# A change to a kernel

A Trainium2 kernel in Tile for eight cores. Each change is traced through the code before it is run; then its result is given, and at the end why.

## The inputs

From the reference program:

~~~python
kernel_name = 'mk_prb_d1_jaxref_r4_7d77a6'
~~~

The reference program's inputs, by name, type and shape, before any split over the cores:

~~~text
L0_attn_queries: bfloat16 [4, 1024, 256]
L0_attn_Wq: bfloat16 [256, 1024]
L0_attn_Wkv: bfloat16 [256, 2048]
L0_attn_Wout: bfloat16 [1024, 256]
L0_attn_bout: bfloat16 [256]
L0_ffn_w_gate: bfloat16 [704, 256]
L0_ffn_w_up: bfloat16 [704, 256]
L0_ffn_w_down: bfloat16 [256, 704]
~~~

## The kernel

This version passes the check below. Parts that the changes do not touch are left out, as marked.

~~~python
import numpy as np
from concourse import bass, mybir
from concourse.libnrt import (
    PhysicalAddress,
    get_dma_mask_from_physical,
    logical_to_physical_core_id,
)
from concourse.masks import make_identity
BF = mybir.dt.bfloat16
F32 = mybir.dt.float32
ALU = mybir.AluOpType
ACT = mybir.ActivationFunctionType
AX = mybir.AxisListType
ENG = mybir.EngineType
NTOK = 1024
HALF = 512
NP = 4
NKT = 8
RN22 = float(2.0**22)
SIXTH = float((1.0 + 2.0**-21) / 6.0)
GUARD_MID = float(127 << 23)
GUARD_DEV = float(96 << 23)
T0 = 17.5
def input_shard_spec():
    return {
        "L0_attn_queries": (("core_a", "core_b"), None, None),
        "L0_ffn_w_gate": (("core_a", "core_b", "hbm"), None),
        "L0_ffn_w_up": (("core_a", "core_b", "hbm"), None),
        "L0_ffn_w_down": (("core_a", "core_b", "hbm"), None),
    }
def _rope_tables():
    inv = 1.0 / 10000.0 ** (np.arange(0, 32, 2, dtype=np.float32) / np.float32(32))
    ang = np.arange(NTOK, dtype=np.float32)[:, None] * inv[None, :].astype(np.float32)
    cos, sin = np.cos(ang).astype(np.float32), np.sin(ang).astype(np.float32)
    c = np.ones((64, NTOK), np.float32)
    s = np.zeros((64, NTOK), np.float32)
    c[0:32:2], c[1:32:2] = cos.T, cos.T
    s[0:32:2], s[1:32:2] = -sin.T, sin.T
    tab = np.stack([np.concatenate([c, c]), np.concatenate([s, s])], axis=1)
    return tab
class Op:
    def __init__(self, eng, cost, fn, deps=(), bg=None, lat=0.2, ring=None):
        self.eng, self.cost, self.fn, self.deps, self.bg, self.lat, self.ring = eng, cost, fn, list(deps), bg, lat, ring
        self.costs = eng if isinstance(eng, dict) else {"DVE": cost, "ACT": cost - 0.1} if eng == "any" else {eng: cost}
        self.end = None
        self.after = []
        self.readers = []
class Planner:
    def __init__(self, t0, rings):
        self.t = {e: t0 for e in ("PE", "DVE", "ACT", "Pool", "SP")}
        self.rings = {k: [[] for _ in range(n)] for k, n in rings.items()}
        self.fill, self.smm, self.pend = [], [], []
    def add(self, *a, **k):
        op = Op(*a, **k)
        (self.smm if op.ring == "s" else self.fill if op.eng == "PE" else self.pend).append(op)
        return op
    def ready(self, op, eng):
        t = self.t[eng]
        for d in op.deps:
            if d.end is None:
                return None
            t = max(t, d.end + (d.lat if d.eng_used != eng or eng != "PE" else 0))
        if op.ring:
            for d in self.rings[op.ring][0]:
# ... lines 65 to 70 left out
    def emit(self, op, eng, start):
        if op.ring:
            r = self.rings[op.ring]
            r.pop(0)
            r.append(op.readers)
        op.eng_used = eng
        op.end = start + op.costs[eng]
        self.t[eng] = op.end
        op.fn(eng)
    def pick(self, eng):
        best = None
        bgs = None
        for op in self.pend:
            if eng not in op.costs:
                continue
            t = self.ready(op, eng)
            if t is None:
                continue
            if len(op.costs) > 1:
                t += 0.25 if eng == "ACT" else op.costs[eng] - min(op.costs.values())
            if op.bg is None:
                if best is None or t < best[0]:
                    best = (t, op)
            else:
                key = (max(t, self.t[eng] + 0.05), op.bg)
                if bgs is None or key < bgs[0]:
# ... lines 97 to 100 left out
    def pick_pe(self):
        c = None
        for i, op in enumerate(self.fill[: self.window]):
            t = self.ready(op, "PE")
            if t is not None and (c is None or t + self.skip * i < c[2]):
                c = (t, op, t + self.skip * i)
        if self.smm:
            t = self.ready(self.smm[0], "PE")
            if t is not None and (c is None or t <= c[0] + self.s_bias):
                return t, self.smm[0]
        return c and c[:2]
    def run(self):
        while self.fill or self.smm or self.pend:
            c = []
            p = self.pick_pe()
            if p:
                c.append((p[0], 1, "PE", p[1]))
            for i, e in enumerate(("DVE", "ACT", "Pool", "SP")):
                p = self.pick(e)
                if p:
                    c.append((p[0], 2 + i, e, p[1]))
            t, _, eng, op = min(c, key=lambda x: x[:2])
            if op.ring == "s":
                self.smm.remove(op)
                self.emit(op, eng, t + (0 if self.last_s else 0.2))
                self.last_s = True
            else:
                (self.fill if eng == "PE" else self.pend).remove(op)
                if eng == "PE":
                    self.last_s = False
                self.emit(op, eng, t)
def kernel(tc, ins, outs):
    nc = tc.nc
    x_in = ins["L0_attn_queries"]
    wq_in, wkv_in = ins["L0_attn_Wq"], ins["L0_attn_Wkv"]
    wo_in, bo_in = ins["L0_attn_Wout"], ins["L0_attn_bout"]
    wg_in, wu_in, wd_in = ins["L0_ffn_w_gate"], ins["L0_ffn_w_up"], ins["L0_ffn_w_down"]
    out = outs[0]
    groups = [list(range(8))]
    import ml_dtypes
    table = nc.inline_tensor(_rope_tables().astype(ml_dtypes.bfloat16), name="rope_table")
# ... lines 142 to 144 left out
    with ExitStack() as es:
        const = es.enter_context(tc.sbuf_pool(name="const", bufs=1))
# ... lines 147 to 151 left out
        dram = es.enter_context(tc.tile_pool(name="dram", bufs=1, space=bass.MemoryType.DRAM))
        psS = es.enter_context(tc.psum_pool(name="psS", bufs=3))
        psM = es.enter_context(tc.psum_pool(name="psM", bufs=2))
        xt = const.tile([128, 8, 256], BF, name="xt")
        wq = const.tile([128, 2, 512], BF, name="wq")
        wk = const.tile([128, 2, 512], BF, name="wk")
        wv = const.tile([128, 2, 512], BF, name="wv")
        tab = const.tile([128, 2, NTOK], BF, name="tab")
        wf = const.tile([128, 3, 176], BF, name="wf")
        bo = const.tile([128, 256], BF, name="bo")
        wo = const.tile([128, 2, 4, 256], BF, name="wo")
        def load_x(eng, t, n, sel):
            eng.dma_start(
                out=xt[:, t : t + n, :],
                in_=x_in[0, bass.ds(sel * HALF + (t % 4) * 128, n * 128), :].rearrange("(t p) d -> p t d", p=128),
            )
        wcols = lambda w, o: w[:, bass.ds(hh * 512 + o, 512)].rearrange("(c p) n -> p c n", p=128)
        with tc.manual_schedule(engines={ENG.SP, ENG.Activation}):
            load_x(nc.sync, 0, 2, oth)
# ... lines 171 to 173 left out
            load_x(nc.scalar, 4, 4, hh)
            nc.sync.dma_start(out=tab[:, :, 0:512], in_=table[:, :, bass.ds(oth * HALF, HALF)])
            nc.scalar.dma_start(out=wv[:], in_=wcols(wkv_in, 1024))
            nc.sync.dma_start(out=tab[:, :, 512:1024], in_=table[:, :, bass.ds(hh * HALF, HALF)])
            for i, w in enumerate((wg_in, wu_in, wd_in)):
                nc.sync.dma_start(out=wf[:, i, :], in_=w[:, :].flatten().rearrange("(p f) -> p f", p=128))
            nc.sync.dma_start(out=bo[:], in_=bo_in[None, :].broadcast_to((128, 256)))
            nc.sync.dma_start(out=wo[:, 0], in_=wo_in[bass.ds(hh * 512, 512), :].rearrange("(c p) n -> p c n", p=128))
            nc.sync.dma_start(out=wo[:, 1], in_=wo_in[bass.ds(oth * 512, 512), :].rearrange("(c p) n -> p c n", p=128))
            zeros = const.tile([128, 512], BF, name="zeros")
            nc.vector.memset(zeros[:], 0.0)
            eps = const.tile([128, 1], F32, name="eps")
            nc.vector.memset(eps[:], 1e-5)
            warm = const.tile([128, 1], F32, name="warm")
            nc.scalar.activation(out=warm[:], in_=eps[:], func=ACT.Sqrt)
        ident = const.tile([128, 128], BF, name="ident")
        make_identity(nc, ident[:])
        V = const.tile([128, NKT, 8, 65], BF, name="V")
        nc.gpsimd.memset(V[:, :, :, 64:65], 1.0)
        ones = const.tile([128, 1], BF, name="ones")
        nc.gpsimd.memset(ones[:], 1.0)
        wqs = const.tile([128, 2, 128], BF, name="wqs")
        wks = const.tile([128, 2, 128], BF, name="wks")
        def swap_cols(eng, dst, src):
            a, b_ = (t.rearrange("p c (n two) -> p c n two", two=2) for t in (src, dst))
            for j in range(2):
                eng.tensor_copy(out=b_[:, :, :, j], in_=a[:, :, :, 1 - j])
        swap_cols(nc.gpsimd, wks[:], wk[:, :, 0:128])
        swap_cols(nc.gpsimd, wqs[:], wq[:, :, 0:128])
        mv = const.tile([128, 8, 2], F32, name="mv")
        rstd = const.tile([128, 8], F32, name="rstd")
        nb = const.tile([128, 8], F32, name="nb")
        xn = const.tile([128, 8, 256], BF, name="xn")
        xnT = const.tile([128, 2, NTOK], BF, name="xnT")
        def ln_stats(ts):
            sts = []
            for t in ts:
                sts.append(small.tile([128, 6], F32, name=f"st{t % 4}"))
                nc.vector.bn_stats(out=sts[-1][:], in_=xt[:, t, :])
            for t, st in zip(ts, sts):
                nc.vector.bn_aggr(out=mv[:, t, :], in_=st[:])
        def ln_rstd(b, neg):
            bs = slice(b * 4, b * 4 + 4)
            sd = small.tile([128, 4], F32, name="sd")
            nc.scalar.activation(out=sd[:], in_=mv[:, bs, 1], func=ACT.Sqrt, bias=eps[:])
            nc.vector.reciprocal(out=rstd[:, bs], in_=sd[:])
            if neg:
                nc.vector.scalar_tensor_tensor(out=nb[:, bs], in0=mv[:, bs, 0], scalar=-1.0, in1=rstd[:, bs], op0=ALU.mult, op1=ALU.mult)
        def ln_xn(t, eng):
            if eng is nc.scalar:
                nc.scalar.activation(out=xn[:, t, :], in_=xt[:, t, :], func=ACT.Identity, scale=rstd[:, t : t + 1], bias=nb[:, t : t + 1])
            else:
                eng.tensor_scalar(
                    out=xn[:, t, :], in0=xt[:, t, :], scalar1=mv[:, t, 0:1], scalar2=rstd[:, t : t + 1],
                    op0=ALU.subtract, op1=ALU.mult,
                )
        def job_xT(tp, act):
            ps = psM.tile([128, 2, 2, 128], BF, name="m", tag="m")
            for i in range(2):
                for c in range(2):
                    nc.tensor.transpose(out=ps[:, c, i, :], in_=xn[:, tp * 2 + i, c * 128 : c * 128 + 128], identity=ident[:])
            (nc.scalar.copy if act else nc.vector.tensor_copy)(
                out=xnT[:, :, tp * 256 : tp * 256 + 256], in_=ps[:].rearrange("p c i q -> p c (i q)")
            )
        pl = Planner(T0, {"m": 2, "s": 3})
        pl.window, pl.s_bias, pl.skip, pl.last_s = 8, 0.1, 0.1, False
        add = pl.add
        E = {"DVE": nc.vector, "ACT": nc.scalar, "Pool": nc.gpsimd, "SP": nc.sync}
        def copy(eng, out, in_):
            (nc.scalar.copy if eng == "ACT" else nc.vector.tensor_copy)(out=out, in_=in_)
        def mtile(shape, dt):
            return psM.tile(shape, dt, name="m", tag="m")
        QT = const.tile([128, NP, NTOK], BF, name="QT")
        KT = const.tile([128, NP, NTOK], BF, name="KT")
        done = {}
        def proj(ps, w, sl):
            for c in range(2):
                nc.tensor.matmul(ps, lhsT=w[:, c, :], rhs=xnT[:, c, sl], start=c == 0, stop=c == 1)
        def qk0(name, w, ws, dst, qb, deps):
            sl = slice(qb * 512, qb * 512 + 512)
            d = {}
            def mm(i, m):
                def f(_):
                    d["ps", i] = mtile([128, 512], F32)
                    proj(d["ps", i][:], m, sl)
                return f
            def t1(_):
                d["t1"] = rope.tile([128, 512], BF, name="t1")
                nc.vector.tensor_tensor(out=d["t1"][:], in0=d["ps", 0][:], in1=tab[:, 0, sl], op=ALU.mult)
            def ev(eng):
                d["t2"] = rope.tile([128, 512], BF, name="t2")
                copy(eng, d["t2"][:], d["ps", 1][:])
            def t2(_):
                nc.vector.tensor_tensor(out=d["t2"][:], in0=d["t2"][:], in1=tab[:, 1, sl], op=ALU.mult)
            def ad(_):
                nc.vector.tensor_tensor(out=dst[:, 0, sl], in0=d["t1"][:], in1=d["t2"][:], op=ALU.add)
# ... lines 270 to 276 left out
        def qk(name, w, dst, p, qb, due):
            sl = slice(qb * 512, qb * 512 + 512)
            d = {}
            def mm(_):
                d["ps"] = mtile([128, 512], F32)
                proj(d["ps"][:], w[:, :, p * 128 : p * 128 + 128], sl)
            def ev(eng):
                d["raw"] = rope.tile([128, 512], BF, name="raw")
                copy(eng, d["raw"][:], d["ps"][:])
            def sw(_):
                d["sw"] = rope.tile([128, 512], BF, name="sw")
                r2, s2 = (t[:].rearrange("(n two) f -> n two f", two=2) for t in (d["raw"], d["sw"]))
                for j in range(2):
                    nc.sync.dma_start(out=s2[:, j, :], in_=r2[:, 1 - j, :])
            def t1(eng):
                E[eng].tensor_tensor(out=dst[:, p, sl], in0=d["raw"][:], in1=tab[:, 0, sl], op=ALU.mult)
            def t2(eng):
                E[eng].tensor_tensor(out=d["sw"][:], in0=d["sw"][:], in1=tab[:, 1, sl], op=ALU.mult)
            def ad(eng):
                E[eng].tensor_tensor(out=dst[:, p, sl], in0=dst[:, p, sl], in1=d["sw"][:], op=ALU.add)
# ... lines 297 to 306 left out
        def ringdep(k):
            return list(rings[k][0])
        def used(k, ops):
            rings[k] = rings[k][1:] + [ops]
        def v(kt):
            d = {}
            def mm(_):
                d["ps"] = mtile([128, 512], F32)
                for c in range(2):
                    nc.tensor.matmul(d["ps"][:], lhsT=xnT[:, c, kt * 128 : kt * 128 + 128], rhs=wv[:, c, :], start=c == 0, stop=c == 1)
            def ev(eng):
                copy(eng, V[:, kt, :, 0:64], d["ps"][:].rearrange("p (h d) -> p h d", d=64))
            a = add("PE", 0.5, mm, [xTop[kt // 2]], ring="m")
            a.readers = [add("any", 0.58, ev, [a])]
            done["V", kt] = a.readers[0]
        def xT(tp):
            d = {}
            def mm(_):
                d["ps"] = mtile([128, 2, 2, 128], BF)
                for i in range(2):
                    for c in range(2):
                        nc.tensor.transpose(out=d["ps"][:, c, i, :], in_=xn[:, tp * 2 + i, c * 128 : c * 128 + 128], identity=ident[:])
            def ev(eng):
                copy(eng, xnT[:, :, tp * 256 : tp * 256 + 256], d["ps"][:].rearrange("p c i q -> p c (i q)"))
            a = add("PE", 0.3, mm, [xnop[tp * 2], xnop[tp * 2 + 1]], ring="m")
            xTop[tp] = add("any", 0.4, ev, [a])
            a.readers = [xTop[tp]]
        def quant(src, dst, n, deps, due):
            nb_ = n // 16
            P = 128
# ... lines 337 to 339 left out
            def f1(_):
                d["am"] = small.tile([P, nb_], F32, name="q_am")
                nc.vector.tensor_reduce(out=d["am"][:], in_=blk(src()), axis=AX.X, op=ALU.max, apply_absolute_value=True)
            def f2(_):
                d["sc"] = small.tile([P, nb_], F32, name="q_sc")
                nc.vector.tensor_scalar(out=d["sc"][:], in0=d["am"][:], scalar1=SIXTH, scalar2=1e-12, op0=ALU.mult, op1=ALU.max)
            def f3(_):
                d["rs"] = small.tile([P, nb_], F32, name="q_rs")
                nc.vector.reciprocal(out=d["rs"][:], in_=d["sc"][:])
            def f4(eng):
                d["v"] = ffn.tile([P, n], F32, name="q_v")
                E[eng].tensor_tensor(out=blk(d["v"][:]), in0=blk(src()), in1=rsb(d["rs"]), op=ALU.mult)
            def f5(eng):
                d["c"] = ffn.tile([P, n], F32, name="q_c")
                if eng == "ACT":
                    nc.scalar.activation(out=d["c"][:], in_=d["v"][:], func=ACT.Abs)
                    return
                nc.vector.tensor_scalar(
                    out=d["c"][:].bitcast(mybir.dt.int32), in0=d["v"][:].bitcast(mybir.dt.int32), scalar1=0x7FFFFFFF,
                    scalar2=None, op0=ALU.bitwise_and,
                )
            def f6(_):
                nc.vector.tensor_scalar(out=d["c"][:], in0=d["c"][:], scalar1=1.0, scalar2=RN22, op0=ALU.max, op1=ALU.mult)
            def f7(_):
                nc.gpsimd.tensor_tensor(out=d["v"][:], in0=d["v"][:], in1=d["c"][:], op=ALU.add)
            def f8(_):
                nc.gpsimd.tensor_tensor(out=d["v"][:], in0=d["v"][:], in1=d["c"][:], op=ALU.subtract)
            def f9(eng):
                E[eng].tensor_tensor(out=blk(dst()), in0=blk(d["v"][:]), in1=rsb(d["sc"]), op=ALU.mult)
# ... lines 369 to 382 left out
        wqd = const.tile([128, 528], BF, name="wqd")
        wdr = dram.tile([3, 22528], BF, name="wdr")
        wrow = const.tile([88, 2, 256], BF, name="wrow")
        wdrow = const.tile([32, 768], BF, name="wdrow")
        nc.gpsimd.memset(wdrow[:, 704:768], 0.0)
        wmine = const.tile([128, 544], BF, name="wmine")
        wall = const.tile([128, 8, 544], BF, name="wall")
        def ffn_weights(deps, due):
            o = quant(lambda: wf[:].rearrange("p a b -> p (a b)"), lambda: wqd[:], 528, deps, due)
            d = {}
            def bounce(_):
                nc.sync.dma_start(out=wdr[:, :].rearrange("a (p f) -> p a f", p=128), in_=wqd[:].rearrange("p (a f) -> p a f", a=3))
                nc.sync.dma_start(out=wrow[:], in_=wdr[0:2, :].rearrange("a (p f) -> p a f", p=88))
                nc.sync.dma_start(out=wdrow[:, 0:704], in_=wdr[2, :].rearrange("(p f) -> p f", p=32))
            def mm(_):
                ps = d["ps"] = mtile([128, 1024], BF)
                for i in range(2):
                    for c in range(2):
                        o_ = (i * 2 + c) * 88
                        nc.tensor.transpose(out=ps[:, o_ : o_ + 88], in_=wrow[:, i, c * 128 : c * 128 + 128], identity=ident[0:88, 0:88])
                for c in range(6):
                    o_ = 352 + c * 32
                    nc.tensor.transpose(out=ps[:, o_ : o_ + 32], in_=wdrow[:, c * 128 : c * 128 + 128], identity=ident[0:32, 0:32])
            def ev(eng):
                copy(eng, wmine[:], d["ps"][:, 0:544])
            def send(_):
                with tc.collective(replica_groups=groups, shared_outs=[wall[:]], sems=1) as cc:
                    (recv,) = cc.sems
                    inc = cc.remote_dma_broadcast_einops(wall[:], wmine[:], remote_sem=recv, repeat="R p f -> S p R f")
                    cc.wait_inc(recv, inc, acquire=[wall[:]])
            o = add("SP", 0.3, bounce, [o], lat=5.5)
            done["wrow"] = o
            def finish():
                a = add("PE", 0.5, mm, [done["wrow"]], ring="m")
                e = add("any", 0.5, ev, [a])
                a.readers = [e]
                done["wall"] = add("Pool", 0.3, send, [e], lat=5.0)
            return finish
        blocks = [(p, 0, 512) for p in range(NP)] + [(p, 512, 256) for p in range(NP)] + [(p, 768, 256) for p in range(NP)]
        OTX = const.tile([128, NP * 512 + 32], BF, name="OTX")
        ORX = const.tile([128, NP * 512 + 32], BF, name="ORX")
        split = lambda t: t[:, 0 : NP * 512].rearrange("p (a q) -> p a q", a=NP)
        RC = [const.tile([128, 32], F32, name=f"RC{q}") for q in range(2)]
        OT = [split(OTX), const.tile([128, NP, 512], BF, name="OT1")]
        OR = split(ORX)
        PT, On, pvop, exps = {}, {}, {}, {"all": []}
        def scores(i):
# ... lines 430 to 432 left out
            for u in range(NKT // per):
                d = {}
                def mm(_, u=u, d=d):
                    s = d["s"] = psS.tile([128, 2, 512], F32, name="s")
                    for j in range(per):
                        kt = u * per + j
                        for h in range(2):
                            r = slice(h * 64, h * 64 + 64)
                            nc.tensor.matmul(
                                s[:, h, j * nq : j * nq + nq], lhsT=KT[r, p, kt * 128 : kt * 128 + 128], rhs=QT[r, p, q0 : q0 + nq],
                                start=True, stop=True, tile_position=(h * 64, 0),
                            )
                def ex(_, u=u, d=d):
                    if u == 0:
                        PT[blk] = ptp.tile([128, NKT, 2, 512], BF, name="PT")
                    nc.scalar.activation(out=PT[blk][:, u], in_=d["s"][:], func=ACT.Exp, scale=0.125)
                deps = [done["K", p, (u * per) // 4], done["Q", p, q0 // 512]]
                a = add("PE", 0.28, mm, deps, ring="s")
                e = add("ACT", 0.91, ex, [a] + (pvop[i - 2] if u == 0 and i >= 2 else []))
                a.readers = [e]
                e.after = exps["all"][-1:]
                exps["all"].append(e)
                exps[i, u] = e
        def pv_mm(ps, blk, h, qt, kt, start, stop):
            p, q0, nq = blk
            per = 512 // nq
            o = (kt % per) * nq + qt * 128
            nc.tensor.matmul(ps, lhsT=PT[blk][:, kt // per, h, o : o + 128], rhs=V[:, kt, 2 * p + h, :], start=start, stop=stop)
        def pv(i):
# ... lines 462 to 466 left out
            nops = []
            banks = [[0], [1]] if n == 4 else [[0, 1]]
            for heads in banks:
                nh = len(heads)
                d = {}
                groups_ = [(h, qt) for h in heads for qt in range(n)]
                def mm(_, g=0, d=d, groups_=groups_, heads=heads, nh=nh):
                    if g == 0:
                        d["ps"] = mtile([128, nh, n, 65], F32)
                    h, qt = groups_[g]
                    for kt in range(NKT):
                        pv_mm(d["ps"][:, h - heads[0], qt, :], blk, h, qt, kt, kt == 0, kt == NKT - 1)
                def nrm(_, d=d, heads=heads, nh=nh):
                    ps = d["ps"]
                    if blk not in On:
                        On[blk] = small.tile([128, 4, 128], BF, name="On")
                    rec = RC[qb][:].rearrange("p (a h t) -> p a h t", a=NP, h=2)[:, p, heads[0] : heads[0] + nh, o : o + n]
                    nc.vector.reciprocal(out=rec, in_=ps[:, :, :, 64])
                    nc.vector.tensor_tensor(
                        out=On[blk][:, 0:n, heads[0] * 64 : heads[0] * 64 + nh * 64].rearrange("p t (h d) -> p h t d", h=nh),
                        in0=ps[:, :, :, 0:64], in1=rec.unsqueeze(3).broadcast_to((128, nh, n, 64)), op=ALU.mult,
                    )
                first = None
                for g in range(4):
                    f = lambda e_, g=g, mm=mm: mm(e_, g)
                    deps = ([exps[i, u] for u in range(8 * nq // 512)] + [done["V", kt] for kt in range(NKT)]) if g == 0 else [last]
                    last = add("PE", 0.3, f, deps, ring="m" if g == 0 else None)
                    first = first or last
                    pvop[i].append(last)
                nop = add("DVE", 0.5, nrm, [last])
                first.readers = [nop]
                nops.append(nop)
            d2 = {}
            def tr(_):
                d2["ps"] = mtile([128, 512], BF)
                for qt in range(n):
                    nc.tensor.transpose(out=d2["ps"][:, qt * 128 : qt * 128 + 128], in_=On[blk][:, qt, :], identity=ident[:])
            def ev(eng):
                copy(eng, OT[qb][:, p, q0 % 512 : q0 % 512 + nq], d2["ps"][:, 0:nq])
            def finish():
                a = add("PE", 0.07 * n, tr, nops, ring="m")
                e = add("any", 0.1 + 0.07 * n, ev, [a])
                a.readers = [e]
                done["OT", i] = e
            return finish
        def exchange():
            def cp(_):
                nc.vector.tensor_copy(out=OTX[:, NP * 512 :], in_=RC[0][:])
            def send(_):
                with tc.collective(replica_groups=groups, shared_outs=[ORX[:]], sems=2) as cc:
                    recv, passed = cc.sems
                    met = cc.remote_sem_update_broadcast(passed).ins
                    for arm in tc.SwitchCoreId([ENG.Pool], n=512):
                        rank = arm.logical % 8
                        lp = arm.logical - rank + (rank ^ 1)
                        pd = logical_to_physical_core_id(lp, arm.node_id_4, trn_type="TRN2")
                        mask = get_dma_mask_from_physical(arm.pa.phys, pd)
                        pa = PhysicalAddress.from_phys(pd)
                        cc.remote_dma_fused([
                            bass.RemoteDMATransfer(
                                dma_engine_mask=mask, srcs=[OTX[:]],
                                dsts=[bass.Dst(ORX[:], rid=pa.rid, pnc=pa.pnc, write_sem=recv.sem)],
                                alu_op=bass.HOSTGEN_ALU_COPY,
                            )
                        ])
                    cc.wait_inc(recv, 16, acquire=[ORX[:]])
                    cc.wait_inc(passed, met.remote_sem_inc(), acquire=[ORX[:]])
            o = add("DVE", 0.1, cp, [done["OT", 3]])
            done["OR"] = add("Pool", 0.3, send, [o], lat=5.0)
        xq = const.tile([128, 4, 256], BF, name="xq")
        xqT = const.tile([128, 2, 512], BF, name="xqT")
        acc = const.tile([128, 4, 256], F32, name="acc")
        hq = [const.tile([128, 768], BF, name=f"hq{t}") for t in range(2)]
        for t in range(2):
            nc.gpsimd.memset(hq[t][:, 704:768], 0.0)
        hT = const.tile([128, 2, 6, 128], BF, name="hT")
        def xquant(tp, due):
            d = {}
            def f(i):
                def g(eng):
                    if i == 0:
                        d["x"] = ffn.tile([128, 2, 256], F32, name="xnf")
                    t = 4 + tp * 2 + i
                    if eng == "ACT":
                        nc.scalar.activation(out=d["x"][:, i, :], in_=xt[:, t, :], func=ACT.Identity, scale=rstd[:, t : t + 1], bias=nb[:, t : t + 1])
                        return
                    nc.vector.tensor_scalar(
                        out=d["x"][:, i, :], in0=xt[:, t, :], scalar1=mv[:, t, 0:1], scalar2=rstd[:, t : t + 1],
                        op0=ALU.subtract, op1=ALU.mult,
                    )
                return g
            def ac(i):
                def g(_):
                    t = tp * 2 + i
                    nc.gpsimd.tensor_tensor(out=acc[:, t, :], in0=xt[:, 4 + t, :], in1=bo[:], op=ALU.add)
                return g
            a0 = add("DVE", 0.33, f(0), [done["K", 0, 1]], bg=due)
# ... lines 564 to 568 left out
            d2 = {}
            def mm(_):
                d2["ps"] = mtile([128, 2, 2, 128], BF)
                for i in range(2):
                    for c in range(2):
                        nc.tensor.transpose(out=d2["ps"][:, c, i, :], in_=xq[:, tp * 2 + i, c * 128 : c * 128 + 128], identity=ident[:])
            def ev(eng):
                copy(eng, xqT[:, :, tp * 256 : tp * 256 + 256], d2["ps"][:].rearrange("p c i q -> p c (i q)"))
            def finish():
                a = add("PE", 0.3, mm, [o], ring="m")
                a.readers = [add("any", 0.4, ev, [a])]
                done["xqT", tp] = a.readers[0]
            return finish
        hf = {}
        def gu(t, j):
            d = {}
            def mm(name, off):
                def f(_):
                    ps = d[name] = mtile([128, 352], F32)
                    for c in range(2):
                        nc.tensor.matmul(
                            ps[:], lhsT=xqT[:, c, t * 128 : t * 128 + 128],
                            rhs=wall[:, j * 4 : j * 4 + 4, off + c * 88 : off + c * 88 + 88], start=c == 0, stop=c == 1,
                        )
                return f
            def th(_):
                d["th"] = ffn.tile([128, 352], F32, name="th")
                nc.scalar.activation(out=d["th"][:], in_=d["g"][:], func=ACT.Tanh, scale=0.5)
            def ha(_):
                d["ha"] = ffn.tile([128, 352], F32, name="ha")
                nc.vector.scalar_tensor_tensor(out=d["ha"][:], in0=d["th"][:], scalar=1.0, in1=d["g"][:], op0=ALU.add, op1=ALU.mult)
            def hm(_):
                if j == 0:
                    hf[t] = ffn.tile([128, 704], F32, name="hf")
                nc.vector.scalar_tensor_tensor(
                    out=hf[t][:, j * 352 : j * 352 + 352], in0=d["ha"][:], scalar=0.5, in1=d["u"][:], op0=ALU.mult, op1=ALU.mult
                )
            a = add("PE", 0.34, mm("g", 0), [done["wall"], done["xqT", t // 2]], ring="m")
            b_ = add("PE", 0.34, mm("u", 176), [a], ring="m")
            o1 = add("ACT", 0.36, th, [a])
            o2 = add("DVE", 0.44, ha, [o1])
            o3 = add("DVE", 0.44, hm, [o2, b_] + (ringdep("hf") if j == 0 else []))
            a.readers, b_.readers = [o2], [o3]
            done["hf", t, j] = o3
        rings["hf"] = [[]] * 2
        def hquant(t, due):
            done["hq", t] = quant(lambda: hf[t][:], lambda: hq[t % 2][:, 0:704], 704,
                                  [done["hf", t, 0], done["hf", t, 1]] + ([done["hT", t - 2]] if t >= 2 else []), due)
            used("hf", [done["hq", t]])
        def htr(t):
            d = {}
            def mm(_):
                d["ps"] = mtile([128, 6, 128], BF)
                for c in range(6):
                    nc.tensor.transpose(out=d["ps"][:, c, :], in_=hq[t % 2][:, c * 128 : c * 128 + 128], identity=ident[:])
            def ev(eng):
                copy(eng, hT[:, t % 2], d["ps"][:])
            a = add("PE", 0.45, mm, [done["hq", t]] + ([done["down", t - 2]] if t >= 2 else []), ring="m")
            a.readers = [add("any", 0.55, ev, [a])]
            done["hT", t] = a.readers[0]
        def down(t):
            d = {}
            def mm(_):
                ps = d["ps"] = mtile([128, 256], F32)
                for c in range(6):
                    nc.tensor.matmul(ps[:], lhsT=hT[:, t % 2, c, :], rhs=wall[:, :, 352 + c * 32 : 384 + c * 32], start=c == 0, stop=c == 5)
            def ad(_):
                nc.vector.tensor_tensor(out=acc[:, t, :], in0=d["ps"][:], in1=acc[:, t, :], op=ALU.add)
            a = add("PE", 0.75, mm, [done["hT", t]], ring="m")
            a.readers = [add("DVE", 0.34, ad, [a, done["acc0", t]])]
            done["down", t] = a.readers[0]
        fin = [const.tile([128, 512], BF, name="finA"), const.tile([128, 514], BF, name="finB")]
        every = [const.tile([128, 8, 512], BF, name="everyA"), const.tile([128, 8, 514], BF, name="everyB")]
        nc.gpsimd.memset(fin[1][:, 512:514], 0.0)
        osrc = [(1, OR, p) for p in range(NP)] + [(0, OT[1], p) for p in range(NP)]
        def out_mm(ps, t, ks):
            for k in ks:
                o, src, p = osrc[k]
                nc.tensor.matmul(ps, lhsT=src[:, p, t * 128 : t * 128 + 128], rhs=wo[:, o, p, :], start=k == 0, stop=k == 7)
        def outp(t):
            d = {}
            def mm(_):
                d["ps"] = mtile([128, 256], F32)
                out_mm(d["ps"][:], t, range(8))
            def ad(_):
                nc.vector.tensor_tensor(out=fin[t // 2][:, t % 2 * 256 : t % 2 * 256 + 256], in0=d["ps"][:], in1=acc[:, t, :], op=ALU.add)
            a = add("PE", 1.0, mm, [done["OR"], done["down", t]] + [done["OT", i] for i in range(4, 8)], ring="m")
            a.readers = [add("DVE", 0.34, ad, [a])]
            done["fin", t] = a.readers[0]
        def gather(b):
            with tc.collective(replica_groups=groups, shared_outs=[every[b][:]], sems=1) as cc:
                (recv,) = cc.sems
                inc = cc.remote_dma_broadcast_einops(every[b][:], fin[b][:], remote_sem=recv, repeat="R p f -> S p R f")
                cc.wait_inc(recv, inc, acquire=[every[b][:]])
        nc.gpsimd.memset(every[1][:], 0.0)
        def gather_root():
            with tc.collective(replica_groups=groups, shared_outs=[every[1][:]], sems=2) as cc:
                recv, passed = cc.sems
                met = cc.remote_sem_update_broadcast(passed).ins
                for arm in tc.SwitchCoreId([ENG.Pool], n=512):
                    rank = arm.logical % 8
                    tr = []
                    for r in range(8):
                        if r == rank:
                            continue
                        pd = logical_to_physical_core_id(arm.logical - rank + r, arm.node_id_4, trn_type="TRN2")
                        pa = PhysicalAddress.from_phys(pd)
                        cols = slice(512 if r else 0, 514)
                        tr.append(bass.RemoteDMATransfer(
                            dma_engine_mask=get_dma_mask_from_physical(arm.pa.phys, pd), srcs=[fin[1][:, cols]],
                            dsts=[bass.Dst(every[1][:, rank, cols], rid=pa.rid, pnc=pa.pnc, write_sem=recv.sem)],
                            alu_op=bass.HOSTGEN_ALU_COPY,
                        ))
                    for t in tr:
                        cc.remote_dma_fused([t])
                cc.wait_inc(recv, 3 * 16 + 4 * 8, acquire=[every[1][:]])
                cc.wait_inc(passed, met.remote_sem_inc(), acquire=[every[1][:]])
        o_view = out[:, :, :].rearrange("b (h f t p) d -> p f (b h) t d", h=2, f=2, p=128)
        def store(b):
            for r in range(8):
                eng = nc.scalar if (b and r % 2) else nc.sync
                eng.dma_start(out=o_view[:, b, r], in_=(fin[1][:, 0:512] if b and not r else every[b][:, r, 0:512]).rearrange("p (t d) -> p t d", d=256))
        def guard_flag():
            dev = const.tile([128, 2, 32], F32, name="dev")
            nc.vector.tensor_scalar(
                out=dev[:, 0, :], in0=ORX[:, NP * 512 :].bitcast(mybir.dt.int16), scalar1=GUARD_MID / 65536, scalar2=65536.0,
                op0=ALU.subtract, op1=ALU.mult,
            )
            nc.vector.tensor_scalar(
                out=dev[:, 1, :], in0=RC[1][:].bitcast(mybir.dt.int32), scalar1=GUARD_MID, scalar2=None, op0=ALU.subtract,
            )
            big = const.tile([128, 1], F32, name="big")
            nc.vector.tensor_reduce(out=big[:], in_=dev[:].rearrange("p a b -> p (a b)"), axis=AX.X, op=ALU.max, apply_absolute_value=True)
            nc.vector.tensor_scalar(out=fin[1][:, 512:513], in0=big[:], scalar1=GUARD_DEV, scalar2=None, op0=ALU.is_gt)
        def dummy():
            ps = psS.tile([128, 2, 512], F32, name="s")
            nc.tensor.matmul(ps[:, 0, :], lhsT=zeros[:, 0:128], rhs=zeros[:], start=True, stop=True)
        with tc.manual_schedule(engines={ENG.PE, ENG.DVE, ENG.Activation}):
            ln_stats(range(4))
            ln_rstd(0, True)
            ln_xn(0, nc.vector)
            ln_xn(1, nc.vector)
            ln_xn(2, nc.vector)
            ln_xn(3, nc.scalar)
            for i in range(12):
                dummy()
            job_xT(0, False)
            job_xT(1, False)
            xTop, xnop = {}, {}
            for tp in range(2):
                xTop[tp] = Op("DVE", 0, None)
                xTop[tp].end, xTop[tp].eng_used = T0, "DVE"
            st = [add("DVE", 0.83, lambda _, a=a: ln_stats((a, a + 1)), bg=-1) for a in (4, 6)]
            def sq(_):
                nonlocal_sd["sd"] = small.tile([128, 4], F32, name="sd")
                nc.scalar.activation(out=nonlocal_sd["sd"][:], in_=mv[:, 4:8, 1], func=ACT.Sqrt, bias=eps[:])
                nc.scalar.activation(out=warm[:], in_=eps[:], func=ACT.Exp)
            nonlocal_sd = {}
            o = add("ACT", 1.6, sq, st)
            o.lat = -1.0
            def rc(_):
                nc.vector.reciprocal(out=rstd[:, 4:8], in_=nonlocal_sd["sd"][:])
                nc.vector.scalar_tensor_tensor(out=nb[:, 4:8], in0=mv[:, 4:8, 0], scalar=-1.0, in1=rstd[:, 4:8], op0=ALU.mult, op1=ALU.mult)
            o = add("DVE", 0.3, rc, [o])
            for t in range(4, 8):
                xnop[t] = add("any", 0.38, lambda e_, t=t: ln_xn(t, E[e_]), [o], bg=-1)
            qk0("K", wk[:], wks[:], KT, 0, [xTop[0], xTop[1]])
            qk0("Q", wq[:], wqs[:], QT, 0, [xTop[0], xTop[1]])
            xT(2)
            xT(3)
            qk("K", wk[:], KT, 1, 0, 3)
            qk("Q", wq[:], QT, 1, 0, 3)
            qk0("K", wk[:], wks[:], KT, 1, [xTop[2], xTop[3]])
            scores(0)
            for kt in range(8):
                v(kt)
                if kt == 3:
                    qk("K", wk[:], KT, 1, 1, 5)
            qk("K", wk[:], KT, 2, 0, 6)
            qk("Q", wq[:], QT, 2, 0, 6)
            fin_w = ffn_weights([done["K", 0, 1]], 4)
            xq0 = xquant(0, 9)
            scores(1)
            f = pv(0)
            qk("K", wk[:], KT, 2, 1, 8)
            f()
            qk("K", wk[:], KT, 3, 0, 10)
            qk("Q", wq[:], QT, 3, 0, 10)
            fin_w()
            xq0()
            scores(2)
            f = pv(1)
            gu(0, 0)
            gu(0, 1)
            f()
            hquant(0, 13)
            qk("K", wk[:], KT, 3, 1, 12)
            qk("Q", wq[:], QT, 0, 1, 14)
            xq1 = xquant(1, 16)
            scores(3)
            f = pv(2)
            gu(1, 0)
            gu(1, 1)
            hquant(1, 16)
            f()
            htr(0)
            qk("Q", wq[:], QT, 1, 1, 16)
            scores(4)
            f = pv(3)
            down(0)
            xq1()
            f()
            exchange()
            gu(2, 0)
            gu(2, 1)
            hquant(2, 20)
            qk("Q", wq[:], QT, 2, 1, 18)
            scores(5)
            f = pv(4)
            htr(1)
            f()
            down(1)
            gu(3, 0)
            gu(3, 1)
            hquant(3, 23)
            qk("Q", wq[:], QT, 3, 1, 20)
            scores(6)
            f = pv(5)
            f()
            htr(2)
            down(2)
            scores(7)
            f = pv(6)
            f()
            htr(3)
            scores(8)
            f = pv(7)
            f()
            outp(0)
            outp(1)
            g0 = add("Pool", 0.3, lambda _: gather(0), [done["fin", 0], done["fin", 1]], lat=6)
            add("SP", 0.3, lambda _: store(0), [g0])
            down(3)
            scores(9)
            f = pv(8)
            f()
            scores(10)
            f = pv(9)
            f()
            scores(11)
            f = pv(10)
            f()
            pl.run()
            last = blocks[-1]
            po = psS.tile([128, 2, 512], F32, name="s")
            for i in range(2):
                out_mm(po[:, i, 0:256], 2 + i, range(7))
            pvt = mtile([128, 2, 2, 65], F32)
            for kt in range(NKT):
                for h in range(2):
                    for qt in range(2):
                        o = (kt % 2) * 256 + qt * 128
                        nc.tensor.matmul(
                            pvt[:, h, qt, :], lhsT=PT[last][:, kt // 2, h, o : o + 128], rhs=V[:, kt, 6 + h, :],
                            start=kt == 0 and h == 0 and qt == 0, stop=kt == NKT - 1, skip_group_check=True,
                        )
            ont = small.tile([128, 4, 128], BF, name="On")
            rec = RC[1][:].rearrange("p (a h t) -> p a h t", a=NP, h=2)[:, NP - 1, :, 2:4]
            nc.vector.reciprocal(out=rec, in_=pvt[:, :, :, 64])
            nc.vector.tensor_tensor(
                out=ont[:, 0:2, :].rearrange("p t (h d) -> p h t d", h=2), in0=pvt[:, :, :, 0:64],
                in1=rec.unsqueeze(3).broadcast_to((128, 2, 2, 64)), op=ALU.mult,
            )
            ptr = mtile([128, 512], BF)
            for qt in range(2):
                nc.tensor.transpose(out=ptr[:, qt * 128 : qt * 128 + 128], in_=ont[:, qt, :], identity=ident[:])
            nc.scalar.copy(out=OT[1][:, NP - 1, 256:512], in_=ptr[:, 0:256])
            guard_flag()
            for i in range(2):
                out_mm(po[:, i, 0:256], 2 + i, [7])
            nc.vector.tensor_tensor(
                out=fin[1][:, 0:512].rearrange("p (t d) -> p t d", d=256), in0=po[:, :, 0:256], in1=acc[:, 2:4, :], op=ALU.add
            )
        gather_root()
        store(1)
        bad = const.tile([128, 1], F32, name="bad")
        nc.vector.tensor_reduce(out=bad[:], in_=every[1][:, :, 512], axis=AX.X, op=ALU.add)
        nc.vector.tensor_tensor(out=bad[:], in0=bad[:], in1=fin[1][:, 512:513], op=ALU.add)
        bad16 = const.tile([128, 1], BF, name="bad16")
        nc.vector.tensor_copy(out=bad16[:], in_=bad[:])
        psb = psM.tile([1, 1], F32, name="m", tag="m")
        nc.tensor.matmul(psb[:], lhsT=bad16[:], rhs=ones[:], start=True, stop=True)
        cnt = const.tile([1, 1], mybir.dt.int32, name="cnt")
        nc.vector.tensor_copy(out=cnt[:], in_=psb[:])
        unsafe = nc.values_load(cnt[0:1, 0:1], min_val=0, max_val=1024)
        def slow_pair(p):
            cols = bass.ds(p * 128, 128)
            w3 = [w[:, :, 0:128] for w in (wq, wk, wv)]
            for i, src in enumerate((wq_in[:, cols], wkv_in[:, cols], wkv_in[:, bass.ds(p * 128 + 1024, 128)])):
                nc.sync.dma_start(out=w3[i], in_=src.rearrange("(c p) n -> p c n", p=128))
            wo3 = wo[:, 0, 0, :]
            nc.sync.dma_start(out=wo3, in_=wo_in[cols, :])
            for i, dst, halves in ((0, QT, (1,)), (1, KT, (0, 1))):
                ws = (wqs, wks)[i]
                swap_cols(nc.vector, ws[:], w3[i])
                for hf_ in halves:
                    sl = slice(hf_ * 512, hf_ * 512 + 512)
                    tt = []
                    for k, w in enumerate((w3[i], ws)):
                        ps = psM.tile([128, 512], F32, name="m", tag="m")
                        proj(ps[:], w, sl)
                        tt.append(rope.tile([128, 512], BF, name=f"t{k + 1}"))
                        nc.vector.tensor_tensor(out=tt[k][:], in0=ps[:], in1=tab[:, k, sl], op=ALU.mult)
                    nc.vector.tensor_tensor(out=dst[:, 0, sl], in0=tt[0][:], in1=tt[1][:], op=ALU.add)
            for g in range(2):
                ps = psM.tile([128, 4, 128], F32, name="m", tag="m")
                for k in range(4):
                    kt = g * 4 + k
                    for c in range(2):
                        nc.tensor.matmul(ps[:, k, :], lhsT=xnT[:, c, kt * 128 : kt * 128 + 128], rhs=w3[2][:, c, :], start=c == 0, stop=c == 1)
                nc.vector.tensor_copy(
                    out=V[:, g * 4 : g * 4 + 4, 0:2, 0:64], in_=ps[:].rearrange("p k (h d) -> p k h d", d=64)
                )
            for t in range(4):
                on = small.tile([128, 4, 128], BF, name="On")[:, 0, :]
                for h in range(2):
                    r = slice(h * 64, h * 64 + 64)
                    s = psS.tile([128, 2, 512], F32, name="s")
                    for k in range(2):
                        nc.tensor.matmul(
                            s[:, k, :], lhsT=QT[r, 0, 512 + t * 128 : 640 + t * 128], rhs=KT[r, 0, k * 512 : k * 512 + 512],
                            start=True, stop=True, tile_position=(h * 64, 0),
                        )
                    mx = small.tile([128, 1], F32, name="mx")
                    nc.vector.tensor_reduce(out=mx[:], in_=s[:].rearrange("p a b -> p (a b)"), axis=AX.X, op=ALU.max)
                    nc.vector.tensor_scalar(out=mx[:], in0=mx[:], scalar1=-0.125, scalar2=None, op0=ALU.mult)
                    pt = ptp.tile([128, NKT, 2, 512], BF, name="PT")
                    pr = pt[:, 0, :, :].rearrange("p a b -> p (a b)")
                    nc.scalar.activation(out=pr, in_=s[:].rearrange("p a b -> p (a b)"), func=ACT.Exp, scale=0.125, bias=mx[:])
                    ps = psM.tile([128, 1024], BF, name="m", tag="m")
                    for kt in range(NKT):
                        nc.tensor.transpose(out=ps[:, kt * 128 : kt * 128 + 128], in_=pr[:, kt * 128 : kt * 128 + 128], identity=ident[:])
                    pq = pt[:, 1, :, :].rearrange("p a b -> p (a b)")
                    nc.vector.tensor_copy(out=pq, in_=ps[:])
                    pv = psM.tile([128, 65], F32, name="m", tag="m")
                    for kt in range(NKT):
                        nc.tensor.matmul(pv[:], lhsT=pq[:, kt * 128 : kt * 128 + 128], rhs=V[:, kt, h, :], start=kt == 0, stop=kt == NKT - 1)
                    rc = small.tile([128, 1], F32, name="rc")
                    nc.vector.reciprocal(out=rc[:], in_=pv[:, 64:65])
                    nc.vector.tensor_scalar(out=on[:, r], in0=pv[:, 0:64], scalar1=rc[:], scalar2=None, op0=ALU.mult)
                ps = psM.tile([128, 128], BF, name="m", tag="m")
                nc.tensor.transpose(out=ps[:], in_=on, identity=ident[:])
                ot = OT[1][:, 0, t * 128 : t * 128 + 128]
                nc.vector.tensor_copy(out=ot, in_=ps[:])
                pf = psM.tile([128, 256], F32, name="m", tag="m")
                nc.tensor.matmul(pf[:], lhsT=ot, rhs=wo3, start=True, stop=True)
                nc.vector.tensor_tensor(out=acc[:, t, :], in0=pf[:], in1=acc[:, t, :], op=ALU.add)
        with tc.If(unsafe > 0):
            with tc.For_i(0, 2 * NP, 1) as p:
                slow_pair(p)
            for b in range(2):
                nc.vector.tensor_copy(out=fin[b][:, 0:512], in_=acc[:, 2 * b : 2 * b + 2, :].rearrange("p t d -> p (t d)"))
            for b in range(2):
                gather(b)
                store(b)
~~~

## The check

Each version is built for the chip and then run in the instruction-level simulator with its race detector on. The run must end, and the outputs must be finite and agree with the reference within bounds. A version can fail by a data race, a semaphore race, a deadlock, NaN or inf, wrong values, a read of memory that it has not written, or a refusal by the build. The simulator fills memory that was never written with NaN and refuses most reads of bytes that still belong to an earlier tile. Tile gives a tile its slot at its first write; tiles of one tag take their slots in the order in which the code first writes them, while other ready work may be reordered; a deadlock over slots is found when the kernel is built. The race detector takes semaphore waits and drains, with what follows from them, as order. Queue order serves between TensorE's matmuls and transposes, except in the row-tile case below; on another engine it does not order a compute instruction's write after an earlier compute instruction's read, whatever the distance. It also counts as data races, when nothing orders them, two engines on one PSUM bank and 32-partition quadrant, reads included; two matmuls from different row tiles of one tiling mode into one bank and quadrant; and two Pool instructions in which different Q7 cores both read or both write the same 16 partitions, the cores being counted from each operand's start partition. A wait on an engine's compute instruction covers its earlier compute instructions. Most reads of SBUF or PSUM bytes last written under another tensor's name are refused, padding included.

## Change 1, to the kernel above

~~~diff
--- before.py
+++ after.py
@@ -638,7 +638,7 @@
             a.readers = [add("DVE", 0.34, ad, [a, done["acc0", t]])]
             done["down", t] = a.readers[0]
         fin = [const.tile([128, 512], BF, name="finA"), const.tile([128, 514], BF, name="finB")]
-        every = [const.tile([128, 8, 512], BF, name="everyA"), const.tile([128, 8, 514], BF, name="everyB")]
+        every = [const.tile([128, 8, 512], BF, name="everyA"), const.tile([128, 8, 512], BF, name="everyB")]
         nc.gpsimd.memset(fin[1][:, 512:514], 0.0)
         osrc = [(1, OR, p) for p in range(NP)] + [(0, OT[1], p) for p in range(NP)]
         def out_mm(ps, t, ks):
@@ -658,31 +658,28 @@
         def gather(b):
             with tc.collective(replica_groups=groups, shared_outs=[every[b][:]], sems=1) as cc:
                 (recv,) = cc.sems
-                inc = cc.remote_dma_broadcast_einops(every[b][:], fin[b][:], remote_sem=recv, repeat="R p f -> S p R f")
+                inc = cc.remote_dma_broadcast_einops(every[b][:], fin[b][:, 0:512], remote_sem=recv, repeat="R p f -> S p R f")
                 cc.wait_inc(recv, inc, acquire=[every[b][:]])
-        nc.gpsimd.memset(every[1][:], 0.0)
+        eflag = const.tile([128, 8, 2], BF, name="eflag")
         def gather_root():
-            with tc.collective(replica_groups=groups, shared_outs=[every[1][:]], sems=2) as cc:
-                recv, passed = cc.sems
-                met = cc.remote_sem_update_broadcast(passed).ins
+            with tc.collective(replica_groups=groups, shared_outs=[every[1][:], eflag[:]], sems=2) as cc:
+                recv, flags = cc.sems
+                inc = cc.remote_dma_broadcast_einops(eflag[:], fin[1][:, 512:514], remote_sem=flags, repeat="R p f -> S p R f")
                 for arm in tc.SwitchCoreId([ENG.Pool], n=512):
                     rank = arm.logical % 8
-                    tr = []
-                    for r in range(8):
-                        if r == rank:
-                            continue
-                        pd = logical_to_physical_core_id(arm.logical - rank + r, arm.node_id_4, trn_type="TRN2")
-                        pa = PhysicalAddress.from_phys(pd)
-                        cols = slice(512 if r else 0, 514)
-                        tr.append(bass.RemoteDMATransfer(
-                            dma_engine_mask=get_dma_mask_from_physical(arm.pa.phys, pd), srcs=[fin[1][:, cols]],
-                            dsts=[bass.Dst(every[1][:, rank, cols], rid=pa.rid, pnc=pa.pnc, write_sem=recv.sem)],
+                    if rank == 0:
+                        cc.wait_inc(recv, 3 * 16 + 4 * 8, acquire=[every[1][:]])
+                        continue
+                    pd = logical_to_physical_core_id(arm.logical - rank, arm.node_id_4, trn_type="TRN2")
+                    pa = PhysicalAddress.from_phys(pd)
+                    cc.remote_dma_fused([
+                        bass.RemoteDMATransfer(
+                            dma_engine_mask=get_dma_mask_from_physical(arm.pa.phys, pd), srcs=[fin[1][:, 0:512]],
+                            dsts=[bass.Dst(every[1][:, rank, :], rid=pa.rid, pnc=pa.pnc, write_sem=recv.sem)],
                             alu_op=bass.HOSTGEN_ALU_COPY,
-                        ))
-                    for t in tr:
-                        cc.remote_dma_fused([t])
-                cc.wait_inc(recv, 3 * 16 + 4 * 8, acquire=[every[1][:]])
-                cc.wait_inc(passed, met.remote_sem_inc(), acquire=[every[1][:]])
+                        )
+                    ])
+                cc.wait_inc(flags, inc, acquire=[eflag[:]])
         o_view = out[:, :, :].rearrange("b (h f t p) d -> p f (b h) t d", h=2, f=2, p=128)
         def store(b):
             for r in range(8):
@@ -822,7 +819,7 @@
             last = blocks[-1]
             po = psS.tile([128, 2, 512], F32, name="s")
             for i in range(2):
-                out_mm(po[:, i, 0:256], 2 + i, range(7))
+                out_mm(po[:, i, 0:256], 2 + i, range(6))
             pvt = mtile([128, 2, 2, 65], F32)
             for kt in range(NKT):
                 for h in range(2):
@@ -845,15 +842,14 @@
             nc.scalar.copy(out=OT[1][:, NP - 1, 256:512], in_=ptr[:, 0:256])
             guard_flag()
             for i in range(2):
-                out_mm(po[:, i, 0:256], 2 + i, [7])
+                out_mm(po[:, i, 0:256], 2 + i, [6, 7])
             nc.vector.tensor_tensor(
                 out=fin[1][:, 0:512].rearrange("p (t d) -> p t d", d=256), in0=po[:, :, 0:256], in1=acc[:, 2:4, :], op=ALU.add
             )
         gather_root()
         store(1)
         bad = const.tile([128, 1], F32, name="bad")
-        nc.vector.tensor_reduce(out=bad[:], in_=every[1][:, :, 512], axis=AX.X, op=ALU.add)
-        nc.vector.tensor_tensor(out=bad[:], in0=bad[:], in1=fin[1][:, 512:513], op=ALU.add)
+        nc.vector.tensor_reduce(out=bad[:], in_=eflag[:, :, 0], axis=AX.X, op=ALU.add)
         bad16 = const.tile([128, 1], BF, name="bad16")
         nc.vector.tensor_copy(out=bad16[:], in_=bad[:])
         psb = psM.tile([1, 1], F32, name="m", tag="m")
~~~

### Trace

1. Hunks in order.
- `every[1]` goes from [128, 8, 514] to [128, 8, 512] BF. `fin[1]` stays at 514 columns.
- `gather(b)` sends `fin[b][:, 0:512]`. `memset(every[1][:], 0.0)` on Pool is removed. `eflag` [128, 8, 2] BF is added.
- In `gather_root` the semaphore `passed` and its broadcast go, and `flags` comes. The flag columns are broadcast to all cores. The 512 data columns go to rank 0 only. The `recv` wait of 80 moves into the arm of rank 0.
- `out_mm` on `po` is split 6 + 2 in place of 7 + 1.
- `bad` is reduced from `eflag[:, :, 0]`; the add of `fin[1][:, 512:513]` is removed.

2. Shapes and space. `every[1]` shrinks by 8 × 2 × 2 = 32 bytes a partition and `eflag` holds 8 × 2 × 2 = 32 bytes, so growth is at most padding. In `gather(1)`, source [128, 512] now matches destination [128, 8, 512] under `"R p f -> S p R f"`. For b = 0, `fin[0]` already has 512 columns, so `[:, 0:512]` is the whole tile. `store` takes `every[b][:, r, 0:512]`, which is within the new width. No index leaves its tensor.

3. The matmul split. Does `po` still get each of eight terms once, with one start? The first calls run k = 0..5 with `start=k == 0`, the later ones k = 6, 7 with `stop=k == 7`. `osrc[6]` is `(0, OT[1], 2)`, the block of pair 2, and `osrc[7]` pair 3. `po` is [128, 2, 512] F32, 4 KiB a partition, so i = 0 and i = 1 lie in different banks. The first matmul in each bank clears the bits of that bank alone; k = 6 and 7 find them set and add. Other matmuls in between write `pvt` and `ptr`, which are "m" tiles in other banks. The Trainium skill's PSUM page clears the accumulate bits over the bank that the output lies in, so these intervening starts leave `po` alone. The sum has the same eight terms.

4. The reader of `po`: the vector add into `fin[1][:, 0:512]` comes after k = 7 in code and depends on both banks. Nothing in this hunk removes a dependency, since Tile draws it from the tile accesses.

5. Who writes `eflag` before `bad` reads it? The source `fin[1][:, 512:514]` is filled by the Pool memset at column 512:514 and then column 512 by `guard_flag`. The broadcast writes all eight rows R on every core S, as the same einops pattern does for `every[0]`, whose row of the own rank is read by `store(0)`. The wait `cc.wait_inc(flags, inc, acquire=[eflag[:]])` stands on every core, outside the arms. The reduce over [128, 8] with stride 2 on VectorE reads SBUF and is legal.

6. Flag value. Before, the row of the own rank in `every[1]` stayed zero in column 512 and the own flag was added separately. Now row `rank` of `eflag` carries the own flag, and the sum covers eight flags. The count is the same on each core, so `unsafe` agrees everywhere.

7. Root count. The old code had 7 senders to each core and waited for 3 × 16 + 4 × 8 = 80. Rank 0 still has senders 1..7, each with one transfer using the mask of its pair. Thus the increments on rank 0 are the same seven, totalling 80. On ranks 1..7 nothing increments `recv` any more, and no wait on `recv` is executed there. No wait waits for a missing increment.

8. Does the order of waits make a cycle? Rank 0 issues its flag broadcast and then waits for `recv`. Rank 3, as a middle trip, issues its broadcast, sends its 512 columns to rank 0 and waits for `flags`. Rank 7 does likewise. No sender waits for something that rank 0 does after its `recv` wait. The removal of `passed` removes a meeting of cores, but the flags of all eight cores must still arrive at each core. No cycle shows.

9. Does the destination on rank 0 have an earlier local access which the remote write might hit? The only earlier access to `every[1]` was the memset, and it is gone. The first read is `store(1)`, after the wait with `acquire=[every[1][:]]` in the arm of rank 0.

10. Now the bytes of `every[1]` on ranks 1..7. `store(1)` is called on every core, outside any arm:
`for r in range(8): ... in_=(fin[1][:, 0:512] if b and not r else every[b][:, r, 0:512])`.
The value of r is a Python index and not the rank. On rank 3: r = 0 reads `fin[1]`, which is written. r = 1 reads `every[1][:, 1, 0:512]`. Its writers in the new code are: the fused transfer, whose destination has `pd` built from `arm.logical - rank`, so it lands on rank 0's core only; the memset, removed; and `gather(1)`, which lies inside `tc.If(unsafe > 0)` after `store(1)`. So no writer exists on rank 3. The same holds for r = 4 and for r = 7.

11. Did an earlier version write them? Before, non-root cores received only `slice(512, 514)`, since `cols = slice(512 if r else 0, 514)`. Columns 0:512 were covered by the memset to zero alone. That memset was what made the seven reads of `store(1)` on ranks 1..7 defined. On rank 0 rows 1..7 get data, and row 0 is never read.

12. Could `shared_outs=[every[1][:]]` count as a write? It declares the tile for the dependency tracking and can give it a slot, but it moves no bytes. The bytes in SBUF remain as they were at start, 7 rows of 1024 bytes on each partition. The DMA of `store(1)` then reads them on seven cores and carries the NaN fill into `out` there. No other write comes earlier, whatever the schedule.

13. Remaining: the slow path overwrites `fin[1]` after a remote send that reads it. This happens only if `unsafe` is positive, and later than step 10. The left-out lines in `scores`, `quant` and the others do not touch `every[1]`.

14. Weighing. The matmul split, the flag path, the counts and the order of waits close. The loss of the memset leaves `store(1)` on ranks 1..7 reading rows 1..7 of `everyB` that nothing wrote, on every schedule. The forecast is a failure by a read of never-written memory; if it were reported by its content, it would appear as NaN in the outputs of these cores. It passes only if such reads on non-root cores go unexamined.

Verdict before the run: it reads memory that it has not written, or goes out of bounds (chance of passing: 12 in 100).

### Result

The version read memory that it had not written, or went out of bounds.

~~~text
concourse.bass_interp.WorkerFailure: Worker process crashed during simulation: 2 (exit code 1), 5 (exit code 1), 6 (exit code 1), 8 (exit code 1)
Worker 2 raised RuntimeError: Attempt to read data for sbuf tensor everyB_203 (id: 48) accessed memory that's uninitialized
(The other workers' errors are in this exception's `raised`, and on stderr.)
~~~

## Trying a fix

Steps 10 to 12 found it: worker 2's `everyB_203` (id 48) is `every[1]`, read by `store(1)` where no data arrives. Workers 5, 6 and 8 also crashed, their messages unprinted. The removed memset must return; restricting the stores would leave `out` unwritten on those cores.

~~~diff
--- before.py
+++ after.py
@@ -661,4 +661,5 @@
                 inc = cc.remote_dma_broadcast_einops(every[b][:], fin[b][:, 0:512], remote_sem=recv, repeat="R p f -> S p R f")
                 cc.wait_inc(recv, inc, acquire=[every[b][:]])
+        nc.gpsimd.memset(every[1][:], 0.0)
         eflag = const.tile([128, 8, 2], BF, name="eflag")
         def gather_root():
~~~

The memset writes all eight rows of 512 columns, so `store(1)` reads zeros away from the root, as before the change. New risk: on rank 0 it must precede the peers' writes; `shared_outs` should still order this, as for the old memset. Counts stay at 80 for `recv` on rank 0, and space is unchanged. A race over the uneven arms or the dropped `passed` could have been hidden, which keeps some doubt. Chance of passing: 76 in 100.

The patched version passed the check.

The pass confirms that the memset ends the refusal and that the refusal hid no second fault in this check; the patched version was not run on a chip. It quiets the check: the stores of rows 1 to 7 in `store(1)` away from rank 0 send zeros, not results. It gives up the memset's removal. "must return" is too wide, since rows 1 to 7 suffice. "leave `out` unwritten" holds only for those rows: `store(0)` and r = 0 still write.

## Why change 1 failed

The deciding rule is the check's refusal of a read of unwritten memory, and that refusal is the simulator's. The acquire of `every[1][:]` orders accesses and writes no byte. In the kernel before the change ranks 1..7 received only `slice(512, 514)`, and the memset alone defined columns 0:512.

On a chip nothing refuses such a read; the stores would carry whatever bytes lay there. Since versions with zeros in those places pass, the outputs of ranks 1..7 are likely not compared, and rank 0 has all its rows; so likely only the checker objects.

The trace in hindsight. Steps 10 and 11 decided it, and both hold. Step 7, "no wait on `recv` is executed there", is false: a dependent after the join, such as `store(1)`, waits for the largest total, 80, and the join pads the arms of ranks 1..7 up to it. So "nothing increments `recv` any more" holds there only of the peers. Step 8, "then waits for `recv`" and "waits for `flags`", is false: `cc.wait_inc` here executes nothing itself; later accesses to the acquired buffers are held for its count. Step 12, "carries the NaN fill into `out`", is false: the simulator refused the read. Its seven cores are not confirmed by the message, which names four workers. The patched version's pass bears out, for the simulator and only together, the `eflag` path, the count of 80 and the 6 + 2 matmul split.

To carry over. When a memset of a push's destination is removed, check on every core whether each later read, such as `store(1)`, still has an earlier writer for all the bytes that it reads.
